# Placing input terms through the TensorEngine for some states of image 0 as well as the last image, with the transposes, reads and issue order this needs

A Trainium2 kernel in raw Bass, reviewed for correctness before it was run.

## The reference

~~~python
import numpy as np
import jax
import jax.numpy as jnp
def _softmax(x, axis=-1):
    return jax.nn.softmax(x, axis=axis)
def _gelu(x):
    return jax.nn.gelu(x, approximate=True)
def _silu(x):
    return jax.nn.silu(x)
def _sigmoid(x):
    return jax.nn.sigmoid(x)
def _layernorm(x, axis=-1, eps=1e-05):
    m = jnp.mean(x, axis=axis, keepdims=True)
    v = jnp.var(x, axis=axis, keepdims=True)
    return (x - m) / jnp.sqrt(v + eps)
def _scatter_add(tgt, idx, src, axis=0):
    return tgt.at[idx].add(src)
def _segment_sum(src, seg, n):
    return jax.ops.segment_sum(src, seg, n)
kernel_name = 'mk_vit_tower_postln_d1_tok_img256_r4_55465c'
def setup_inputs(seed: int=0):
    np.random.seed(seed)
    _w = jnp.asarray
    def _rec_inputs():
        import jax
        import jax.numpy as jnp
        _rk = jax.random.key(seed)
        x = 7.22013e-05 + 1.00017 * jax.random.normal(jax.random.fold_in(_rk, 1), (4, 1, 1024, 64), jnp.float32)
        return x
    x = _rec_inputs()
    def _L0_tok_setup():
        import jax, jax.numpy as jnp
        import numpy as np
        T, D_IN, D_INT, D_OUT, B = (1024, 64, 64, 64, 8)
        key = jax.random.key(seed)
        ks = jax.random.split(key, 12)
        s_in = 1.0 / np.sqrt(D_IN)
        s_int = 1.0 / np.sqrt(D_INT)
        return {'x_batched': jax.random.normal(ks[0], (B, 1, T, D_IN), dtype=jnp.float32), 'd_gamma_batched': jax.random.uniform(ks[1], (T, T), dtype=jnp.float32), 'Wq': jax.random.uniform(ks[2], (D_IN, D_INT), jnp.float32, -s_in, s_in), 'bq': jax.random.uniform(ks[3], (D_INT,), jnp.float32, -s_in, s_in), 'Wk': jax.random.uniform(ks[4], (D_IN, D_INT), jnp.float32, -s_in, s_in), 'bk': jax.random.uniform(ks[5], (D_INT,), jnp.float32, -s_in, s_in), 'Wv': jax.random.uniform(ks[6], (D_IN, D_INT), jnp.float32, -s_in, s_in), 'bv': jax.random.uniform(ks[7], (D_INT,), jnp.float32, -s_in, s_in), 'Wo': jax.random.uniform(ks[8], (D_INT, D_OUT), jnp.float32, -s_int, s_int), 'bo': jax.random.uniform(ks[9], (D_OUT,), jnp.float32, -s_int, s_int), 'prelu_a': jnp.float32(0.25)}
    _L0_tok_all = _L0_tok_setup()
    _L0_tok_in = {k: v for k, v in _L0_tok_all.items() if k in ('d_gamma_batched', 'Wq', 'bq', 'Wk', 'bk', 'Wv', 'bv', 'Wo', 'bo', 'prelu_a')}
    del _L0_tok_all
    def _L0_attn_setup():
        import jax, jax.numpy as jnp
        import numpy as np
        B, T, D = (4, 1024, 64)
        EXPAND, D_STATE = (2, 16)
        INNER = D * EXPAND
        key = jax.random.key(seed)
        ks = jax.random.split(key, 8)
        s = 0.02
        return {'x': jax.random.normal(ks[0], (B, T, D), jnp.float32), 'W_in': jax.random.normal(ks[1], (D, 2 * INNER), jnp.float32) * s, 'b_in': jnp.zeros((2 * INNER,), jnp.float32), 'W_conv': jax.random.normal(ks[2], (INNER, INNER), jnp.float32) * s, 'b_conv': jnp.zeros((INNER,), jnp.float32), 'A_log': jax.random.normal(ks[3], (INNER, D_STATE), jnp.float32) * 0.01, 'W_bc': jax.random.normal(ks[4], (INNER, 2 * D_STATE), jnp.float32) * s, 'b_bc': jnp.zeros((2 * D_STATE,), jnp.float32), 'W_dt': jax.random.normal(ks[5], (INNER, INNER), jnp.float32) * s, 'b_dt': jnp.zeros((INNER,), jnp.float32), 'W_out': jax.random.normal(ks[6], (INNER, D), jnp.float32) * s, 'b_out': jnp.zeros((D,), jnp.float32)}
    _L0_attn_all = _L0_attn_setup()
    _L0_attn_in = {k: v for k, v in _L0_attn_all.items() if k in ('W_in', 'b_in', 'W_conv', 'b_conv', 'A_log', 'W_bc', 'b_bc', 'W_dt', 'b_dt', 'W_out', 'b_out')}
    del _L0_attn_all
    def _L0_ffn_setup():
        import jax, jax.numpy as jnp
        import numpy as np
        B, T, IN_DIM = (64, 64, 64)
        HID, OUT_DIM = (128, 64)
        N_LAYERS, N_EXPERTS, N_SHARED = (2, 16, 1)
        key = jax.random.key(seed)
        ks = jax.random.split(key, 10)
        s = 0.02
        x = jax.random.normal(ks[0], (B, T, IN_DIM), dtype=jnp.float32)
        route_id = jax.random.randint(ks[1], (B,), 0, N_EXPERTS)
        Wi = jax.random.normal(ks[2], (HID, IN_DIM), dtype=jnp.float32) * s
        bi = jnp.zeros((HID,), dtype=jnp.float32)
        Wr = jax.random.normal(ks[3], (N_LAYERS, N_EXPERTS, HID, HID), dtype=jnp.float32) * s
        br = jax.random.normal(ks[4], (N_LAYERS, N_EXPERTS, HID), dtype=jnp.float32) * s
        Ws = jax.random.normal(ks[5], (N_LAYERS, N_SHARED, HID, HID), dtype=jnp.float32) * s
        bs = jax.random.normal(ks[6], (N_LAYERS, N_SHARED, HID), dtype=jnp.float32) * s
        Wo = jax.random.normal(ks[7], (OUT_DIM, HID), dtype=jnp.float32) * s
        bo = jnp.zeros((OUT_DIM,), dtype=jnp.float32)
        return {'x': x, 'route_id': route_id, 'Wi': Wi, 'bi': bi, 'Wr': Wr, 'br': br, 'Ws': Ws, 'bs': bs, 'Wo': Wo, 'bo': bo}
    _L0_ffn_all = _L0_ffn_setup()
    _L0_ffn_in = {k: v for k, v in _L0_ffn_all.items() if k in ('route_id', 'Wi', 'bi', 'Wr', 'br', 'Ws', 'bs', 'Wo', 'bo')}
    del _L0_ffn_all
    return {'x': x, 'L0_tok_d_gamma_batched': _L0_tok_in['d_gamma_batched'], 'L0_tok_Wq': _L0_tok_in['Wq'], 'L0_tok_bq': _L0_tok_in['bq'], 'L0_tok_Wk': _L0_tok_in['Wk'], 'L0_tok_bk': _L0_tok_in['bk'], 'L0_tok_Wv': _L0_tok_in['Wv'], 'L0_tok_bv': _L0_tok_in['bv'], 'L0_tok_Wo': _L0_tok_in['Wo'], 'L0_tok_bo': _L0_tok_in['bo'], 'L0_tok_prelu_a': _L0_tok_in['prelu_a'], 'L0_attn_W_in': _L0_attn_in['W_in'], 'L0_attn_b_in': _L0_attn_in['b_in'], 'L0_attn_W_conv': _L0_attn_in['W_conv'], 'L0_attn_b_conv': _L0_attn_in['b_conv'], 'L0_attn_A_log': _L0_attn_in['A_log'], 'L0_attn_W_bc': _L0_attn_in['W_bc'], 'L0_attn_b_bc': _L0_attn_in['b_bc'], 'L0_attn_W_dt': _L0_attn_in['W_dt'], 'L0_attn_b_dt': _L0_attn_in['b_dt'], 'L0_attn_W_out': _L0_attn_in['W_out'], 'L0_attn_b_out': _L0_attn_in['b_out'], 'L0_ffn_route_id': _L0_ffn_in['route_id'], 'L0_ffn_Wi': _L0_ffn_in['Wi'], 'L0_ffn_bi': _L0_ffn_in['bi'], 'L0_ffn_Wr': _L0_ffn_in['Wr'], 'L0_ffn_br': _L0_ffn_in['br'], 'L0_ffn_Ws': _L0_ffn_in['Ws'], 'L0_ffn_bs': _L0_ffn_in['bs'], 'L0_ffn_Wo': _L0_ffn_in['Wo'], 'L0_ffn_bo': _L0_ffn_in['bo']}
def reference(x, L0_tok_d_gamma_batched, L0_tok_Wq, L0_tok_bq, L0_tok_Wk, L0_tok_bk, L0_tok_Wv, L0_tok_bv, L0_tok_Wo, L0_tok_bo, L0_tok_prelu_a, L0_attn_W_in, L0_attn_b_in, L0_attn_W_conv, L0_attn_b_conv, L0_attn_A_log, L0_attn_W_bc, L0_attn_b_bc, L0_attn_W_dt, L0_attn_b_dt, L0_attn_W_out, L0_attn_b_out, L0_ffn_route_id, L0_ffn_Wi, L0_ffn_bi, L0_ffn_Wr, L0_ffn_br, L0_ffn_Ws, L0_ffn_bs, L0_ffn_Wo, L0_ffn_bo):
    import jax
    import jax.numpy as jnp
    def _L0_tok_ref(x_batched, d_gamma_batched, Wq, bq, Wk, bk, Wv, bv, Wo, bo, prelu_a):
        import jax, jax.numpy as jnp
        import numpy as np
        T, D_IN, D_INT, D_OUT, B = (1024, 64, 64, 64, 8)
        x = x_batched.reshape(x_batched.shape[0], T, D_IN)
        q = x @ Wq + bq
        k = x @ Wk + bk
        v = x @ Wv + bv
        scores = jnp.einsum('btd,bsd->bts', q, k)
        retained = jnp.einsum('bts,bsd->btd', d_gamma_batched * scores, v)
        y = retained @ Wo + bo
        out = jnp.where(y >= 0, y, prelu_a * y)
        return out
    def _L0_attn_ref(x, W_in, b_in, W_conv, b_conv, A_log, W_bc, b_bc, W_dt, b_dt, W_out, b_out):
        import jax, jax.numpy as jnp
        import numpy as np
        B, T, D = (4, 1024, 64)
        EXPAND, D_STATE = (2, 16)
        INNER = D * EXPAND
        x_proj = x @ W_in + b_in
        x_main, x_gate = jnp.split(x_proj, 2, axis=-1)
        x_conv = jax.nn.silu(x_main @ W_conv + b_conv)
        A = -jnp.exp(A_log)
        x_bc = x_conv @ W_bc + b_bc
        B_proj, C_proj = jnp.split(x_bc, 2, axis=-1)
        dt = jax.nn.softplus(x_conv @ W_dt + b_dt)
        def scan_step(h, inputs):
            x_t, dt_t, B_t, C_t = inputs
            A_bar = jnp.exp(dt_t[..., None] * A)
            B_bar = dt_t[..., None] * B_t[:, None, :]
            h_new = A_bar * h + B_bar * x_t[..., None]
            y_t = (h_new * C_t[:, None, :]).sum(axis=-1)
            return (h_new, y_t)
        tm = lambda a: jnp.swapaxes(a, 0, 1)
        h0 = jnp.zeros((x.shape[0], INNER, D_STATE), x_conv.dtype)
        _, y_seq = jax.lax.scan(scan_step, h0, (tm(x_conv), tm(dt), tm(B_proj), tm(C_proj)))
        y = jnp.swapaxes(y_seq, 0, 1)
        y = y * jax.nn.silu(x_gate)
        return y @ W_out + b_out
    def _L0_ffn_ref(x, route_id, Wi, bi, Wr, br, Ws, bs, Wo, bo):
        import jax, jax.numpy as jnp
        import numpy as np
        B, T, IN_DIM = (64, 64, 64)
        HID, OUT_DIM = (128, 64)
        N_LAYERS, N_EXPERTS, N_SHARED = (2, 16, 1)
        flat = x.reshape(-1, x.shape[-1])
        n_tok = flat.shape[0]
        route = jnp.repeat(route_id, n_tok // route_id.shape[0])
        h = jax.nn.relu(flat @ Wi.T + bi)
        n_layers, n_experts = (Wr.shape[0], Wr.shape[1])
        for l in range(n_layers):
            shared = (jnp.einsum('nd,shd->snh', h, Ws[l]) + bs[l][:, None, :]).mean(axis=0)
            routed = jnp.zeros_like(h)
            for e in range(n_experts):
                ye = h @ Wr[l, e].T + br[l, e]
                routed = routed + jnp.where((route == e)[:, None], ye, 0.0)
            h = jax.nn.relu(shared + routed + h)
        out = h @ Wo.T + bo
        return out.reshape(*x.shape[:-1], out.shape[-1])
    h = _L0_tok_ref(x, L0_tok_d_gamma_batched, L0_tok_Wq, L0_tok_bq, L0_tok_Wk, L0_tok_bk, L0_tok_Wv, L0_tok_bv, L0_tok_Wo, L0_tok_bo, L0_tok_prelu_a)
    h = _layernorm(h + _L0_attn_ref(h, L0_attn_W_in, L0_attn_b_in, L0_attn_W_conv, L0_attn_b_conv, L0_attn_A_log, L0_attn_W_bc, L0_attn_b_bc, L0_attn_W_dt, L0_attn_b_dt, L0_attn_W_out, L0_attn_b_out), axis=-1)
    h = _layernorm(h + _L0_ffn_ref(h, L0_ffn_route_id, L0_ffn_Wi, L0_ffn_bi, L0_ffn_Wr, L0_ffn_br, L0_ffn_Ws, L0_ffn_bs, L0_ffn_Wo, L0_ffn_bo), axis=-1)
    return h
_drawn_inputs = setup_inputs
def setup_inputs(seed=0):
    import zlib
    import numpy as np
    out = dict(_drawn_inputs(seed))
    spreads = {'L0_attn_b_in': (0.0, 0.8),
     'L0_attn_b_conv': (0.0, 0.8),
     'L0_attn_b_bc': (0.0, 0.8),
     'L0_attn_b_dt': (0.0, 0.8),
     'L0_attn_b_out': (0.0, 2.0),
     'L0_ffn_bi': (0.0, 0.498),
     'L0_ffn_bo': (0.0, 0.1)}
    factors = {'L0_tok_bo': 8.0,
     'L0_attn_W_in': 4.143,
     'L0_attn_W_conv': 5.052,
     'L0_attn_A_log': 27.121,
     'L0_attn_W_bc': 4.727,
     'L0_attn_W_dt': 8.0,
     'L0_attn_W_out': 4.169,
     'L0_ffn_Wi': 2.729,
     'L0_ffn_Wr': 7.148,
     'L0_ffn_br': 8.0,
     'L0_ffn_Ws': 7.238,
     'L0_ffn_bs': 8.0}
    for name, (base, spread) in spreads.items():
        noise = np.random.default_rng([zlib.crc32(name.encode()), seed]).standard_normal(out[name].shape)
        drawn = base * np.exp(spread * noise) if base else spread * noise
        out[name] = jnp.asarray(drawn.astype(out[name].dtype))
    for name, factor in factors.items():
        out[name] = (out[name] * factor).astype(out[name].dtype)
    return out
~~~

## The kernel before

This version failed with a data race:

~~~text
RaceCondition: Single-core race (core 0)
WRITE(ub) without proper synchronization with prior op WRITE(ub) which is Pool instruction #91, but this WRITE is only synchronized with Pool instructions through #88.
Prior Instruction I-3791 :  PL TensorTensor wait:S[half_scans_done]>=90 out=[dt.float32@ub_set+512:[[3072, 128], [1, 512]]] in=[dt.float32@u_set+1024:[[2048, 128], [1, 512]], dt.float32@b_row_set+1024:[[3072, 128], [1, 512]]] op=AluOpType.mult  update:S[half_ub_by_gpsimd_ready]++1
Current Instruction I-3798 :  PL TensorTensor wait:S[half_scans_done]>=90 out=[dt.float32@ub_set+512:[[3072, 128], [1, 512]]] in=[dt.float32@u_set+1024:[[2048, 128], [1, 512]], dt.float32@b_row_set+1536:[[3072, 128], [1, 512]]] op=AluOpType.mult  update:S[half_ub_by_gpsimd_ready]++1
~~~

Parts that the change does not touch are left out, as marked.

~~~python
from collections import namedtuple
from contextlib import ExitStack
import concourse.bass as bass
from concourse import mybir
F32 = mybir.dt.float32
BF16 = mybir.dt.bfloat16
I32 = mybir.dt.int32
ALU = mybir.AluOpType
ACT = mybir.ActivationFunctionType
AX = mybir.AxisListType
P = 128
IMAGES = 4
T = 1024
D = 64
INNER = 128
STATES = 16
HID = 128
EXPERTS = 16
LAYERS = 2
HALF = T // 2
TILES = T // P
GROUPS = 64
GROUPS_IMG = GROUPS // IMAGES
GROUP = T // GROUPS_IMG
STEPS = STATES
EPS = 1e-5
SPLIT = (IMAGES - 1,)
Job = namedtuple("Job", "image state first halves at")
JOBS = []
for _b in range(IMAGES):
    for _first in (0, HALF) if _b in SPLIT else (0,):
        for _s in range(STATES):
            _halves = 1 if _b in SPLIT else 2
            JOBS.append(Job(_b, _s, _first, _halves, JOBS[-1].at + JOBS[-1].halves if JOBS else 0))
TOTAL = 2 * STATES * IMAGES
JOB_OF = {job.at + i: q for q, job in enumerate(JOBS) for i in range(job.halves)}
PLACED_STATES = {IMAGES - 1: (2, 4, 6, 8, 10, 12, 14)}
PLACED_JOBS = [q for q, job in enumerate(JOBS) if job.state in PLACED_STATES.get(job.image, ())]
VECTOR_JOBS = [q for q, job in enumerate(JOBS) if job.state in ((0, 4, 8, 10, 14) if job.image not in SPLIT else (0, 5, 11))]
KEPT_JOBS = sorted(VECTOR_JOBS + PLACED_JOBS)
GPSIMD_JOBS = [q for q in range(len(JOBS)) if q not in KEPT_JOBS]
LAST_JOB = len(JOBS) - 1
FIRST_WORK_USES, WORK_USES = 12, 22
SIDE_BC, SIDE_Q, SIDE_K0, SIDE_V, SIDE_K1 = range(5)
SIDE_USES = 5
SIDE_AT = {11: SIDE_Q, 12: SIDE_K0, 13: SIDE_V, 14: SIDE_K1}
USE_YT, USE_OUT1, USE_VAR1, USE_F0, USE_L1, USE_L2, USE_OUT2, USE_VAR2, USE_ROWS = 0, 2, 3, 4, 6, 8, 10, 11, 12
TAIL_USES = 13
TAIL_SETUP = 3
EARLY, LATE = 0, 1
RESIDUAL, REST, WHOLE = range(3)
TAIL_FILL = {
    (2, EARLY): ((USE_YT, WHOLE),), (2, LATE): ((USE_YT + 1, WHOLE),), (3, LATE): ((USE_OUT1, RESIDUAL),),
    (4, LATE): ((USE_OUT1, REST),), (5, LATE): ((USE_VAR1, WHOLE),), (6, LATE): ((USE_F0, WHOLE),),
    (7, LATE): ((USE_F0 + 1, WHOLE),), (8, LATE): ((USE_L1, WHOLE),), (9, LATE): ((USE_L1 + 1, WHOLE),),
    (11, LATE): ((USE_L2, WHOLE),), (12, LATE): ((USE_L2 + 1, WHOLE),), (13, LATE): ((USE_OUT2, RESIDUAL),),
    (14, LATE): ((USE_OUT2, REST),), (15, LATE): ((USE_VAR2, WHOLE),), (17, EARLY): ((USE_ROWS, WHOLE),),
}
ACT_TAIL = {4: USE_OUT1, 5: USE_VAR1, 6: USE_F0, 7: USE_F0 + 1, 14: USE_OUT2, 15: USE_VAR2, 17: USE_ROWS}
DVE_TAIL = {2: USE_YT, 3: USE_YT + 1, 6: USE_VAR1, 8: USE_L1, 11: USE_L1 + 1, 12: USE_L2, 13: USE_L2 + 1, 16: USE_VAR2}
TAIL_FROM = {
    USE_OUT1: (USE_YT, USE_YT + 1), USE_L1: (USE_F0,), USE_L1 + 1: (USE_F0 + 1,), USE_L2: (USE_L1,),
    USE_L2 + 1: (USE_L1 + 1,), USE_OUT2: (USE_L2, USE_L2 + 1),
}
ALONE = IMAGES - 1
LAST_STEPS = 19
TAIL_AT = (2, 3, 4, 5, 6, 7, 9, 10, 12, 13, 14, 15, 17, 18, 19, 20, 21, 22, 23)
RELUS = (USE_L1, USE_L1 + 1, USE_L2, USE_L2 + 1)
HALF_PE = {20: "y", 21: "out1", 22: "var1", 24: "f", 25: "layer1", 27: "layer2", 28: "out2", 29: "var2", 31: "rows"}
HALF_ACT = {20: "y", 22: "square1", 23: "log1", 24: "f", 26: "layer1", 28: "layer2", 29: "square2", 30: "log2", 31: "rows"}
HALF_DVE = {21: "y", 23: "var1", 30: "var2"}
FULL_Y, FULL_OUT1, FULL_VAR1, FULL_F, FULL_L1, FULL_L2, FULL_OUT2, FULL_VAR2, FULL_ROWS = 1, 3, 4, 5, 7, 9, 11, 12, 13
F_YG, F_IN, F_L1, F_L2 = 1, 2, 3, 4
WARM_FROM, WARM_TO = 2, 20
BIAS_ROWS = 96
BIAS_STEPS = 6
PACK = [
    ("w_q", D), ("w_k", P), ("wvb", P), ("wo_tok", D), ("w_main_t", 2 * D), ("w_conv", INNER), ("b_main", 1),
    ("b_conv", 1), ("bo_tok", 1), ("prelu_a", 1), ("eps", 1), ("a_log", STATES),
    ("ident", P), ("w_gate", INNER), ("b_gate", 1), ("w_bc", 2 * STATES), ("b_bc", 1),
    ("w_dt", INNER), ("b_dt", 1), ("w_out_t", INNER), ("b_out", 1), ("w_i", HID), ("b_i", 1),
    ("w_o_t", HID), ("b_o", 1), ("centre", P), ("average", P), ("biases", LAYERS * HID), ("w_s", LAYERS * HID), ("expert", 1), ("always", 1),
]
PACK_AT = {}
PACK_COLS = 0
for _name, _cols in PACK:
    PACK_AT[_name] = (PACK_COLS, _cols)
    PACK_COLS += _cols
PACK_FIRST = PACK_AT["ident"][0]
def vit_layer(nc, xT, gammaT, packed, routed_w, route, out):
    with ExitStack() as ctx:
        def sb(name, shape, dt=F32):
            return ctx.enter_context(nc.sbuf_tensor(name, shape, dt))
        def ps(name, shape):
            return ctx.enter_context(nc.psum_tensor(name, shape, F32))
        def sem(name):
            return ctx.enter_context(nc.semaphore(name))
        pack = sb("pack", [P, PACK_COLS])
        gam = sb("gam", [P, TILES, T])
        expert_w = sb("expert_w", [P, LAYERS, EXPERTS + 1, HID])
        group_w = sb("group_w", [P, GROUPS_IMG, LAYERS, HID])
        wvo = sb("wvo", [P, D])
        w_mc = sb("w_mc", [P, INNER])
        b_mc = sb("b_mc", [P, 1])
        neg_a = sb("neg_a", [P, STATES])
        neg_ba = sb("neg_ba", [P, 2])
        route_i = sb("route_i", [BIAS_ROWS, GROUPS], I32)
        route_f = sb("route_f", [BIAS_ROWS, GROUPS])
        route_eq = sb("route_eq", [BIAS_ROWS, GROUPS])
        onehot = sb("onehot", [BIAS_ROWS, GROUPS], BF16)
        bias_w = sb("bias_w", [BIAS_ROWS, LAYERS * HID], BF16)
        route_ok = sb("route_ok", [1, 2, GROUPS])
        route_x = sb("route_x", [1, GROUPS], I32)
        w_out_c = sb("w_out_c", [P, D])
        w_o_c = sb("w_o_c", [P, D])
        b_c = sb("b_c", [P, 2])
        x_in = sb("x_in", [P, T])
# ... lines 118 to 156 left out
        bc_dram = nc.dram_tensor("bc_dram", (IMAGES, 2 * STATES, T), F32, kind="Internal").ap()
# ... lines 158 to 231 left out
        PHASES = range(-1, IMAGES + 2)
        def parts(p, n):
            k = STEPS * p + n
            if 0 <= p < IMAGES and p in SPLIT:
                return [(2 * k, 2 * k + 1), (2 * k + 1, 2 * k + 2)]
            return [(2 * k, 2 * k + 2)]
# ... lines 238 to 246 left out
        def step_of(p, n):
            head = p + 1 if p + 1 < IMAGES else None
            following = p + 2 if p + 2 < IMAGES else None
            return head, following, STEPS * p + n
        def scanned(k):
            return 0 <= k < STEPS * IMAGES
        def end_of(q):
            return JOBS[q].at + JOBS[q].halves
        def begun(low, high):
            return [q for q, job in enumerate(JOBS) if low <= job.at < high]
        def ended(low, high):
# ... lines 258 to 270 left out
        def placed_made(q):
            return sum(JOBS[s].halves for s in PLACED_JOBS if s < q)
        def placed_left(q):
            earlier = [s for s in PLACED_JOBS if s < q and (JOBS[q].halves == 2 or JOBS[s].halves == 2
                                                            or placed_made(s) % 2 == placed_made(q) % 2)]
            return placed_made(earlier[-1]) + JOBS[earlier[-1]].halves if earlier else 0
        def order_of_placed(b):
            return sorted(PLACED_STATES).index(b)
        def job_with(made, jobs, piece):
            return [q for q in jobs if made(q) <= piece < made(q) + JOBS[q].halves][0]
# ... lines 281 to 284 left out
        def b_loads(k):
            return 16 * sum(s % 3 == k % 3 and any(q not in PLACED_JOBS for q in begun(2 * s, 2 * s + 2)) for s in range(k + 1))
        def ring(at, halves):
            return slice(at % 6 * HALF, (at % 6 + halves) * HALF)
# ... lines 289 to 324 left out
        def _(sp):
# ... lines 326 to 345 left out
            def load_b(k):
# ... lines 347 to 349 left out
                if k >= 3:
                    for q in begun(2 * (k - 3), 2 * (k - 2)):
                        if q not in PLACED_JOBS:
                            sp.wait_ge(*ub_made(q))
                wanted = [q for q in begun(2 * k, 2 * k + 2) if q not in PLACED_JOBS]
                if b in SPLIT and len(wanted) == 1:
                    job = JOBS[wanted[0]]
# ... lines 357 to 373 left out
            for p in PHASES:
                for n in range(STEPS):
# ... lines 376 to 383 left out
                    if scanned(k + 2):
                        load_c(k + 2)
                    if n == STEPS - 1 and p + 3 < IMAGES:
                        if head == 0:
                            sp.wait_ge(next_full, 4)
# ... lines 389 to 419 left out
        def _(pe):
# ... lines 421 to 528 left out
            def states_out(q):
# ... lines 530 to 532 left out
                else:
                    pe.wait_ge(hc_ready, end_of(q))
                if job.state == 0 and job.image:
                    pe.wait_ge(y_read, job.image)
                for c in range(job.halves * TILES // 2):
                    at, to = job.at % 6 * HALF + c * P, job.first + c * P
# ... lines 539 to 552 left out
            def transpose_u(b):
# ... lines 554 to 556 left out
                for i in range(2):
# ... lines 558 to 568 left out
                    mm.then_inc(u_t_full, 1)
            def place_terms(q):
                job = JOBS[q]
                pe.wait_ge(term_ready, placed_made(q) + job.halves)
                pe.wait_ge(scan_done, job.at + job.halves - 2)
                rows_sb = placed_rows[job.image][placed_made(q) % 2]
                for c in range(job.halves * TILES // 2):
                    at = two_banks(job.at, job.halves).start + c * P
# ... lines 577 to 666 left out
                        pe.wait_ge(scan_done, TOTAL)
                        pe.wait_ge(tail_read, TAIL_SETUP + TAIL_USES * ALONE)
                    for i, bank in enumerate((bank_a, bank_b)):
                        pe.wait_ge(half_y_read[g], 1 + i)
                        for c in range(TILES // 4):
                            at = g * HALF + i * HALF // 2 + c * P
                            mm = nc.tensor.transpose(bank[:, c * P:(c + 1) * P], y_t[:, at:at + P], ident)
                        mm.then_inc(full, 1)
                if part == "out1":
                    for i in range(2):
                        pe.wait_ge(half_f_ready[g][i], F_YG)
                        mm = nc.tensor.matmul(bank_c[D * i:D * i + D, chunk(0)], w_out_c[:, :], half_f[g][:, chunk(i)],
                                              start=False, stop=True, skip_group_check=True)
                    mm.then_inc(full, 1)
                if part == "var1":
                    pe.wait_ge(half_sq[g], 1)
                    nc.tensor.matmul(bank_a[:, chunk(0)], const("average"), half_q[g], start=True, stop=True)\
                        .then_inc(full, 1)
                if part == "f":
                    pe.wait_ge(half_out[g], 1)
                    for i, bank in enumerate((bank_a, bank_b)):
                        nc.tensor.matmul(bank[:, chunk(0)], const("w_i", D, D * i), half_h1[g][D * i:D * i + D, :],
                                         start=True, stop=True).then_inc(full, 1)
                if part == "layer1":
                    half_layer(g, 0, 0, bank_a, chunk(0))
                    half_layer(g, 0, 1, bank_b, chunk(0))
                    nc.tensor.matmul(bank_c[:, chunk(0)], const("centre"), half_h1[g], start=True, stop=False,
                                     skip_group_check=True)
                if part == "layer2":
                    half_layer(g, 1, 0, bank_a, chunk(1))
                    half_layer(g, 1, 1, bank_b, chunk(1))
                if part == "out2":
                    for i in range(2):
                        pe.wait_ge(half_f_ready[g][i], F_L2)
                        mm = nc.tensor.matmul(bank_c[D * i:D * i + D, chunk(0)], w_o_c[:, :], half_f[g][:, chunk(i)],
                                              start=False, stop=True, skip_group_check=True)
                    mm.then_inc(full, 1)
                if part == "var2":
                    pe.wait_ge(half_sq[g], 2)
                    nc.tensor.matmul(bank_b[:, chunk(0)], const("average"), half_q[g], start=True, stop=True)\
                        .then_inc(full, 1)
                if part == "rows":
                    pe.wait_ge(half_out[g], 2)
                    for c in range(TILES // 4):
                        mm = nc.tensor.transpose(bank_a[:, c * P:(c + 1) * P], half_y[g][:, c * P:(c + 1) * P], ident)
                    mm.then_inc(full, 1)
            def centred_weights():
                pe.wait_ge(tail_read, 2)
                pe.wait_ge(s_pack2, 16)
                centre64 = const("centre", D)[:, 0:D]
                nc.tensor.matmul(tail[:, 128:192], const("w_out_t", D), centre64, start=True, stop=True)
                nc.tensor.matmul(tail[:, 192:256], const("w_o_t", D), centre64, start=True, stop=True)
                nc.tensor.matmul(tail[:, 256:257], const("centre"), const("b_out"), start=True, stop=True)
                mm = nc.tensor.matmul(tail[:, 257:258], const("centre"), const("b_o"), start=True, stop=True)
                mm.then_inc(tail_full, 1)
            first_projections()
            scores(0, 0)
            first_values()
            folded_weights()
            for p in range(-1, IMAGES):
                for n in range(STEPS):
                    head, following, k = step_of(p, n)
                    for b, m in last_steps(p, n, 0):
                        last_part(b, m, EARLY)
                    if head is not None and n + 1 < TILES:
                        scores(head, n + 1)
                    if head is not None and n < TILES:
                        retention(head, n)
                    for i, (start, end) in enumerate(parts(p, n)):
                        if i:
                            for b, m in last_steps(p, n, i):
                                last_part(b, m, EARLY)
                        if p == ALONE and WARM_FROM <= 2 * n + i < WARM_TO:
                            if 2 * n + i == WARM_FROM:
                                pe.wait_ge(u_t_read, 2 * order_of_placed(ALONE) + 2)
                            keep_warm(work[:, HALF:T], 1)
                        if p == ALONE and 2 * n + i >= 24:
                            if 2 * n + i == 24:
                                pe.wait_ge(tail_read, TAIL_SETUP + TAIL_USES * ALONE)
                            keep_warm(tail, 1)
                        for q in begun(start + 1, end + 1) if p == ALONE else begun(start + 2, end + 2):
                            if q in PLACED_JOBS and (p == ALONE or JOBS[q].image == 0):
                                place_terms(q)
                        for q in ended(start - 4, end - 4):
                            states_out(q)
                        if p == ALONE:
                            for b, m in last_steps(p, n, i):
                                last_part(b, m, LATE)
                            if 2 * n + i in HALF_PE:
                                if HALF_PE[2 * n + i] == "y":
                                    half_residual(0, half_banks(0)[2])
                                half_tail(0, HALF_PE[2 * n + i])
                    if head is not None and n == 9:
                        conv_product(head)
                    if head is not None and n == 10:
                        from_xc(head)
                    if head == ALONE and n == 11:
                        transpose_bc(ALONE)
                    if head == ALONE and n == 14:
                        transpose_u(ALONE)
                    if head == 0 and n == 11:
                        next_projections()
                    if following is not None and head > 0 and n in SIDE_AT:
                        side_projection(head, SIDE_AT[n])
                    if following is not None and n == STEPS - 1:
                        scores(following, 0)
                    if p != ALONE:
                        for b, m in last_steps(p, n, 0):
                            last_part(b, m, LATE)
                    if head is not None and n == 9:
                        gate_product(head)
                    if p == -1 and n == 8:
                        centred_weights()
                        keep_warm(slot, 2)
            def end_of_program():
                half_residual(1, half_banks(1)[2])
                for q in ended(TOTAL - 4, TOTAL - 2):
                    states_out(q)
                pe.wait_ge(scan_done, TOTAL)
                keep_warm(slot, 1)
                for q in ended(TOTAL - 2, TOTAL):
                    states_out(q)
                keep_warm(slot, 1)
                half_tail(1, "y")
                keep_warm(slot, 1)
                half_tail(1, "out1")
                keep_warm(slot, 1)
                half_tail(1, "var1")
                keep_warm(slot, 3)
                half_tail(1, "f")
                keep_warm(slot, 1)
                half_tail(1, "layer1")
                half_tail(1, "layer2")
                keep_warm(slot, 1)
                half_tail(1, "out2")
                keep_warm(slot, 1)
                half_tail(1, "var2")
                keep_warm(slot, 3)
                half_tail(1, "rows")
            end_of_program()
        @block.scalar
        def _(act):
            act.dma_start(pack[:, 0:PACK_FIRST], packed[:, 0:PACK_FIRST]).then_inc(s_pack, 16)
            act.dma_start(pack[:, PACK_FIRST:], packed[:, PACK_FIRST:]).then_inc(s_pack2, 16)
            act.preload_act_table_set("natural_log_exp_and_others")
            act.dma_start(route_i[:, :], route.partition_broadcast(BIAS_ROWS)).then_inc(s_route, 16)
            act.wait_ge(s_pack, 16)
            nc.scalar.activation(neg_a[:, :], const("a_log"), ACT.Exp).then_inc(s_ea, 1)
            at = PACK_AT["bo_tok"][0]
            nc.scalar.activation(neg_ba[:, :], pack[:, at:at + 2], ACT.Copy, scale=-1.0).then_inc(s_neg, 1)
            def decay_exp(q, target, columns):
                job = JOBS[q]
                if job.state == 0 and job.first == 0:
                    act.wait_ge(delta_ready, 2 * job.image + 2)
                    if job.image == 0:
                        act.wait_ge(s_na, 1)
                op = nc.scalar.activation(target, delta[:, job.image % 2, columns], ACT.Exp,
                                          scale=neg_a[:, job.state:job.state + 1])
                op.then_inc(decay_ready, (columns.stop - columns.start) // HALF)
            def own_decay(q):
                made, halves = kept_made(q), JOBS[q].halves
                if made >= 2:
                    act.wait_ge(scan_done, end_of(job_with(kept_made, KEPT_JOBS, made + halves - 3)))
                decay_exp(q, decay_own[:, two_banks(made, halves)], tokens(q))
            def fill_slot(q):
                job = JOBS[q]
                if on_vector(q) and job.state == 0 and job.first == 0:
                    act.wait_ge(u_ready, job.image + 1)
                if q == 0:
                    act.wait_ge(next_read, 3)
                in_halves = job.halves == 2 and q > 0 and halved(q - 1)
                for at, halves in ((job.at, 1), (job.at + 1, 1)) if in_halves else ((job.at, job.halves),):
                    if at + halves > 2:
                        act.wait_ge(scan_done, at + halves - 2)
                    first = job.first + (at - job.at) * HALF
                    columns = slice(first, first + halves * HALF)
                    if on_vector(q):
                        nc.scalar.activation(slot[:, two_banks(at, halves)], u[:, job.image % 2, columns], ACT.Copy)\
                            .then_inc(u_copied, halves)
                    else:
                        decay_exp(q, slot[:, two_banks(at, halves)], columns)
            def read_bc_t(b):
                act.wait_ge(bc_t_full, order_of_placed(b) + 1)
                source = acc_r if b == ALONE else tail
                nc.scalar.activation(bc_t[b][:, 0:2 * P], source[:, 0:2 * P], ACT.Copy).then_inc(bc_t_read, 1)
            def read_u_t(b):
                before = 2 * order_of_placed(b)
                for i in range(2):
# ... lines 855 to 858 left out
            def scale_terms(q):
                job, made = JOBS[q], placed_made(q)
                if job.image == ALONE and made == placed_made(PLACED_JOBS[0]) or q == PLACED_JOBS[0] or \
                        JOBS[PLACED_JOBS[PLACED_JOBS.index(q) - 1]].image != job.image:
                    act.wait_ge(u_t_read, 2 * order_of_placed(job.image) + 2)
                    act.wait_ge(bc_t_read, order_of_placed(job.image) + 1)
                if placed_left(q):
                    act.wait_ge(term_placed, placed_left(q))
                rows_sb = placed_rows[job.image][made % 2]
                for c in range(job.halves * TILES // 2):
                    token = job.first // P + c
                    at = token % 2 * P + 2 * STATES * (token // 2) + job.state
                    op = nc.scalar.activation(rows_sb[:, c * P:(c + 1) * P], u_t[job.image][:, token * P:(token + 1) * P],
                                              ACT.Identity, scale=bc_t[job.image][:, at:at + 1])
                op.then_inc(term_ready, job.halves)
            def first_evictions():
# ... lines 875 to 965 left out
            def half_tail(g, part):
                bank_a, bank_b, bank_c = half_banks(g)
                full = half_full[g]
                if part == "y":
                    act.wait_ge(hc_used, 2 * STEPS * ALONE + STATES * (g + 1))
                    if g == 0:
                        act.wait_ge(*tail_filled(ALONE - 1, USE_YT + 1))
                    for i in range(2):
                        columns = slice(g * HALF + i * HALF // 2, g * HALF + (i + 1) * HALF // 2)
                        nc.scalar.activation(y_t[:, columns], acc_y[:, columns], ACT.Copy).then_inc(half_y_read[g], 1)
                if part in ("square1", "square2"):
                    second = part == "square2"
                    act.wait_ge(full, FULL_OUT2 if second else FULL_OUT1)
                    nc.scalar.activation(half_q[g], bank_c[:, chunk(0)], ACT.Square, bias=b_c[:, second:second + 1])\
                        .then_inc(half_sq[g], 1)
                    if second:
                        act.wait_ge(half_out[g], 1)
                    nc.scalar.activation(half_x[g], bank_c[:, chunk(0)], ACT.Identity, bias=b_c[:, second:second + 1])\
                        .then_inc(half_x_ready[g], 1)
                if part in ("log1", "log2"):
                    second = part == "log2"
                    bank = bank_b if second else bank_a
                    act.wait_ge(full, FULL_VAR2 if second else FULL_VAR1)
                    nc.scalar.activation(bank[:, chunk(0)], bank[:, chunk(0)], ACT.Ln, bias=const("eps"))\
                        .then_inc(half_log[g], 1)
                    act.wait_ge(half_log[g], 3 if second else 1)
                    nc.scalar.activation(bank[:, chunk(0)], bank[:, chunk(0)], ACT.Exp, scale=-0.5)\
                        .then_inc(half_log[g], 1)
                if part == "f":
                    for i, bank in enumerate((bank_a, bank_b)):
                        if g == 0 or i == 0:
                            act.wait_ge(full, FULL_F + i)
                            nc.scalar.activation(half_f[g][:, chunk(i)], bank[:, chunk(0)], ACT.Relu, bias=const("b_i"))\
                                .then_inc(half_f_ready[g][i], 1)
                if part in ("layer1", "layer2"):
                    second = part == "layer2"
                    for i, bank in enumerate((bank_a, bank_b)):
                        if g == 0 or i == 1:
                            act.wait_ge(full, (FULL_L2 if second else FULL_L1) + i)
                            nc.scalar.activation(half_f[g][:, chunk(i)], bank[:, chunk(second)], ACT.Relu)\
                                .then_inc(half_f_ready[g][i], 1)
                if part == "rows":
                    act.wait_ge(full, FULL_ROWS)
                    nc.scalar.activation(half_res[g], bank_a[:, chunk(0)], ACT.Copy).then_inc(half_rows[g], 1)
            first_evictions()
            for p in PHASES:
                for n in range(STEPS):
                    head, following, k = step_of(p, n)
                    if head is not None and n == 9:
                        convolution(head)
                    for i, (start, end) in enumerate(parts(p, n)):
                        for q in begun(start + 2, end + 2):
                            if q not in PLACED_JOBS:
                                fill_slot(q)
                        if i == 0 and head is not None:
                            if n == 7:
                                prelu_parts(head)
                            if n == 9:
                                gates(head)
                                if head == 0:
                                    side_eviction(head, SIDE_BC)
                                act.preload_act_table_set("natural_log_exp_and_others")
                            if n == 10:
                                if head > 0:
                                    side_eviction(head, SIDE_BC)
                                softplus_parts(head)
                            if n == 11:
                                softplus_curve(head)
                        if i == 0 and following is not None and head > 0 and n in SIDE_AT:
                            side_eviction(head, SIDE_AT[n])
                        for b, m in last_steps(p, n, i):
                            last_part(b, m)
                        if p == ALONE and 2 * n + i in HALF_ACT:
                            half_tail(0, HALF_ACT[2 * n + i])
                        for q in range(len(JOBS)):
                            if own_limit(start) <= JOBS[q].at < own_limit(end) and q in KEPT_JOBS:
                                own_decay(q)
                                if q in PLACED_JOBS:
                                    scale_terms(q)
                    if head == ALONE and n == 12:
                        read_bc_t(ALONE)
                    if head == ALONE and n == 15:
                        read_u_t(ALONE)
                    if head is not None and n == 8:
                        act.preload_act_table_set("silu_and_others")
            def end_of_program():
                half_tail(1, "y")
                half_tail(1, "square1")
                half_tail(1, "log1")
                half_tail(1, "f")
                half_tail(1, "layer1")
                half_tail(1, "layer2")
                half_tail(1, "square2")
                half_tail(1, "log2")
                half_tail(1, "rows")
            end_of_program()
        @block.gpsimd
        def _(pool):
            def combine_weights():
                pool.wait_ge(s_pack2, 16)
                for layer in range(LAYERS):
                    at = PACK_AT["w_s"][0] + layer * HID
                    nc.gpsimd.tensor_tensor(expert_w[:, layer, EXPERTS, :], pack[:, at:at + HID], ident, ALU.add)\
                        .then_inc(s_ws, 1)
                pool.wait_ge(s_ws, 2)
                pool.wait_ge(s_rw, 16)
                for layer in range(LAYERS):
                    w = expert_w[:, layer, 0:EXPERTS, :]
                    nc.gpsimd.tensor_tensor(w, w, expert_w[:, layer, EXPERTS, :].unsqueeze(1)
                                            .broadcast_to([P, EXPERTS, HID]), ALU.add).then_inc(s_cw, 1)
                pool.wait_ge(s_cw, 2)
                pool.sem_inc(s_cw, 1)
            def drive(q):
                job, made = JOBS[q], gpsimd_made(q)
                k = job.at // 2
                if job.state == 1 and job.first == 0:
                    pool.wait_ge(u_ready, job.image + 1)
                pool.wait_ge(b_loaded[k % 3], b_loads(k))
                if made + job.halves > 6:
                    pool.wait_ge(scan_done, end_of(job_with(gpsimd_made, GPSIMD_JOBS, made + job.halves - 7)))
                nc.gpsimd.tensor_tensor(ub[:, ring(made, job.halves)], u[:, job.image % 2, tokens(q)],
                                        b_row[:, ring(job.at, job.halves)], ALU.mult).then_inc(ub_ready, job.halves)
            def weigh(q):
                job = JOBS[q]
                k, here = job.at // 2, ring(job.at, job.halves)
                pool.wait_ge(scan_done, end_of(q))
                pool.wait_ge(c_loaded[k % 3], 16 * (k // 3 + 1))
                if end_of(q) > 6:
                    pool.wait_ge(hc_used, end_of(q) - 6)
                nc.gpsimd.tensor_tensor(hc[:, here], h[:, here], c_row[:, here], ALU.mult).then_inc(hc_ready, job.halves)
            combine_weights()
            for p in PHASES:
                for n in range(STEPS):
                    for start, end in parts(p, n):
                        for q in ended(start - 2, end - 2):
                            if q != LAST_JOB:
                                weigh(q)
                        for q in begun(start + 2, end + 2):
                            if not on_vector(q):
                                drive(q)
        @block.vector
        def _(dve):
            nc.vector.memset(kT[:, 0:2 * INNER], 0.0).then_inc(s_mc0, 1)
            nc.vector.memset(x_in[D:P, :], 0.0).then_inc(s_ones, 1)
            dve.wait_ge(s_ones, 1)
            nc.vector.memset(x_in[D:D + 1, :], 1.0).then_inc(s_ones, 1)
            dve.wait_ge(tail_full, 1)
            nc.vector.tensor_copy(wvo[:, :], tail[:, 0:D]).then_inc(s_wvo, 1)
            dve.wait_ge(s_wvo, 1)
            dve.sem_inc(tail_read, 1)
            dve.wait_ge(s_ea, 1)
            nc.vector.tensor_scalar(neg_a[:, :], neg_a[:, :], -1.0, None, ALU.mult).then_inc(s_na, 1)
            dve.wait_ge(first_full, 3)
            nc.vector.tensor_copy(kT[:, HALF:T], work[:, HALF:T]).then_inc(first_read2, 1)
            def folded_weights():
                dve.wait_ge(tail_full, 2)
                dve.wait_ge(s_pack, 16)
                nc.vector.tensor_copy(w_mc[:, :], tail[:, 192:192 + INNER]).then_inc(s_wvo, 1)
                nc.vector.tensor_tensor(b_mc[:, :], tail[:, 320:321], const("b_conv"), ALU.add).then_inc(s_wvo, 1)
                dve.wait_ge(s_wvo, 3)
                dve.sem_inc(tail_read, 1)
            def next_evictions(uses):
                for use in uses:
                    dve.wait_ge(next_full, use + 1)
# ... lines 1130 to 1298 left out
            for p in PHASES:
                for n in range(STEPS):
# ... lines 1301 to 1305 left out
                    if p == -1 and n == 1:
                        folded_weights()
                    for i, (start, end) in enumerate(parts(p, n)):
                        for q in ended(start, end):
                            if q:
                                scan_job(q)
# ... lines 1312 to 1342 left out
def kernel(**inputs):
# ... lines 1344 to 1397 left out
    arrays = {
        "xT": np.ascontiguousarray(a["x"].reshape(IMAGES, T, D).transpose(0, 2, 1)),
        "gammaT": np.ascontiguousarray(tok["d_gamma_batched"].T),
        "packed": packed,
# ... lines 1402 to 1405 left out
    args = [nc.dram_tensor(name, v.shape, mybir.dt.from_np(v.dtype), kind="ExternalInput").ap()
            for name, v in arrays.items()]
    out = nc.dram_tensor("out", (IMAGES, T, D), F32, kind="ExternalOutput").ap()
# ... lines 1409 to 1412 left out
~~~

## The change

The change moves the input term of states 3, 5 and 7 of image 0 off GpSimd. ScalarE scales rows of the transposed u by columns of the transposed B, and the TensorEngine places the result straight into the PSUM slot that the scan reads. The transposes of B/C and u for image 0 are issued during the head phase; ScalarE reads B/C back in step 11 of that phase and u at the end of step 0 of phase 0. In phase 0 `place_terms` now follows `states_out`, so that finished states leave before the TensorEngine waits for a free slot.

~~~diff
--- before.py
+++ after.py
@@ -33,9 +33,9 @@
             _halves = 1 if _b in SPLIT else 2
             JOBS.append(Job(_b, _s, _first, _halves, JOBS[-1].at + JOBS[-1].halves if JOBS else 0))
 TOTAL = 2 * STATES * IMAGES
 JOB_OF = {job.at + i: q for q, job in enumerate(JOBS) for i in range(job.halves)}
-PLACED_STATES = {IMAGES - 1: (2, 4, 6, 8, 10, 12, 14)}
+PLACED_STATES = {0: (3, 5, 7), IMAGES - 1: (2, 4, 6, 8, 10, 12, 14)}
 PLACED_JOBS = [q for q, job in enumerate(JOBS) if job.state in PLACED_STATES.get(job.image, ())]
 VECTOR_JOBS = [q for q, job in enumerate(JOBS) if job.state in ((0, 4, 8, 10, 14) if job.image not in SPLIT else (0, 5, 11))]
 KEPT_JOBS = sorted(VECTOR_JOBS + PLACED_JOBS)
 GPSIMD_JOBS = [q for q in range(len(JOBS)) if q not in KEPT_JOBS]
@@ -743,13 +743,18 @@
                         if p == ALONE and 2 * n + i >= 24:
                             if 2 * n + i == 24:
                                 pe.wait_ge(tail_read, TAIL_SETUP + TAIL_USES * ALONE)
                             keep_warm(tail, 1)
-                        for q in begun(start + 1, end + 1) if p == ALONE else begun(start + 2, end + 2):
-                            if q in PLACED_JOBS and (p == ALONE or JOBS[q].image == 0):
-                                place_terms(q)
+                        if p == ALONE:
+                            for q in begun(start + 1, end + 1):
+                                if q in PLACED_JOBS:
+                                    place_terms(q)
                         for q in ended(start - 4, end - 4):
                             states_out(q)
+                        if p == 0:
+                            for q in begun(start + 2, end + 2):
+                                if q in PLACED_JOBS:
+                                    place_terms(q)
                         if p == ALONE:
                             for b, m in last_steps(p, n, i):
                                 last_part(b, m, LATE)
                             if 2 * n + i in HALF_PE:
@@ -763,8 +768,12 @@
                     if head == ALONE and n == 11:
                         transpose_bc(ALONE)
                     if head == ALONE and n == 14:
                         transpose_u(ALONE)
+                    if head == 0 and n == 10:
+                        transpose_bc(0)
+                    if head == 0 and n == 13:
+                        transpose_u(0)
                     if head == 0 and n == 11:
                         next_projections()
                     if following is not None and head > 0 and n in SIDE_AT:
                         side_projection(head, SIDE_AT[n])
@@ -1045,8 +1054,12 @@
                     if head == ALONE and n == 12:
                         read_bc_t(ALONE)
                     if head == ALONE and n == 15:
                         read_u_t(ALONE)
+                    if head == 0 and n == 11:
+                        read_bc_t(0)
+                    if p == 0 and n == 0:
+                        read_u_t(0)
                     if head is not None and n == 8:
                         act.preload_act_table_set("silu_and_others")
             def end_of_program():
                 half_tail(1, "y")
~~~

## The check

The check is the build for the chip, then a run in the instruction-level simulator with its race detector on. The run must end, and the outputs must be finite and agree with the reference within bounds. The ways it can end:

A. it passes
B. a data race: two accesses to the same memory (SBUF, PSUM or DRAM) that nothing orders, a PSUM bank conflict among them
C. a semaphore race: a wait that different increments can meet, or an increment or clear that is not ordered with a wait and can change what the wait sees
D. deadlock or hang: instructions wait on each other for ever, whether the build finds the cycle, the simulator stops, or the run times out
E. NaN or inf turns up in an output or on the way
F. wrong values: finite, but they differ from the reference by more than the check allows
G. a read of memory that was never written or still holds another tile's data, or an access out of bounds
H. the build refuses the kernel: no space, an operand or instruction that the hardware rules do not allow, or a check of the builder such as low-precision accumulation
I. the chip stops the program with an error

## The review, before the run

**GpSimd and `ub` (least trusted).** The earlier race message decodes exactly. `b_row_set+1024` is half 2 of the six-half ring, and `u_set+1024` is image 3. The prior write is therefore the job at 98, state 2 of image 3, which is a placed job. The current write has `b_row_set+1536`, the job at 99, state 3.

In that version `gpsimd_made` is 66 for state 1 and 67 for both state 2 and state 3, because state 2 is not in `GPSIMD_JOBS`. 67 % 6 = 1 gives `ub_set+512` for both. Piece 67+1-7 = 61 belongs to state 12 of image 2, which ends at 90, the printed wait. So Pool drives placed jobs: `if not on_vector(q): drive(q)` lets them through. The message shows that `on_vector` is false for them.

The diff touches neither that loop nor `on_vector`. It adds three more placed jobs, much earlier in the run.

**Image 0 traced.** Vector states are 0, 4, 8, 10, 14 and placed states are 3, 5, 7, so GpSimd owns 1, 2, 6, 9 and so on. The Pool order is drive(1), weigh(0), drive(2), weigh(1), drive(3), weigh(2), weigh(3), drive(5).
- drive(1) has made = 0 and drive(2) has made = 2.
- drive(3) and drive(5) both have made = 4, so both write `ub[:, ring(4, 2)]`, halves 4 and 5. drive(6) has made = 4 too.
- 4+2 is not above 6, so `drive` takes no `scan_done` wait.

Between drive(3) and drive(5), weigh(3) waits `scan_done` >= 8 and `hc_used` >= 2. Scan 3 takes its term from the placed PSUM slot. The latest drive known behind these waits is drive(2), through scan 2. `hc_used` >= 2 reaches back only to weigh(0). No wait covers drive(3). This is the same write-after-write on `ub`, about 90 half scans earlier.

**`b_row`.** drive(3) also reads ring(6, 2), halves 0 and 1. `load_b(3)` loads nothing because `wanted` is empty, and `b_loads(3)` is only 16, so it reads state 0's rows. `load_b(6)` rewrites those halves and skips the `ub_made` wait under `if q not in PLACED_JOBS`. Depending on how far ahead SP runs, this may be reported first. It is a data race as well.

**`ub_ready` counts.** Each stray drive adds 2. Scan 6 needs 6 and can be released by drive(3), so values would be wrong too if the run went on.

**TensorE order in phase 0.** `place_terms(3)` runs at k = 2 after `states_out(0)` and after that step's scores and retention. It waits `scan_done` >= 6, which jobs 0 to 2 supply. Issuing `states_out` first also gives weigh(3) its `hc_used` >= 2. No cycle is visible.

**ScalarE order.** `scale_terms(3)` needs `u_t_read` >= 2 from `read_u_t(0)`, at the end of phase 0 step 0. Job 3 is at 6, so this is safe while `own_limit` leads by no more than 4. That function is not shown.

**Transposes.** `transpose_bc(0)` follows `from_xc(0)` at n = 10 and is read from `tail` at n = 11, after the `centred_weights` use at n = 8. The guards are in omitted lines. `transpose_u(0)` at n = 13 is read only in phase 0. If its banks are also needed by `scores(1, 0)` at n = 15, a stall is conceivable.

**Counting.** `order_of_placed` becomes 0 for image 0 and 1 for the last image. ScalarE's waits on `u_t_read` and `bc_t_read` scale with it, and so does the TensorEngine's wait on `u_t_read` ahead of `keep_warm`.

**Shapes.** `placed_rows`, `bc_t` and `u_t` are indexed by image. They should follow `PLACED_STATES`, but their allocation is hidden, so a small build risk remains. Numerics bring nothing new beyond the last image's path.

Chances: A 2%, B 86%, C 2%, D 4%, E 0.5%, F 1%, G 1%, H 3%, I 0.5%.

Forecast: B

## The result

The version failed with a data race.

~~~text
RaceCondition: Single-core race (core 0)
WRITE(ln_x) without proper synchronization with prior op READ(ln_x) which is DVE instruction #38, but this WRITE is only synchronized with DVE instructions through #35.
Prior Instruction I-4155 : DVE TensorCopy wait:S[biases_split]>=2 out=[dt.bfloat16@bias_w_set+8192:[[256, 32], [1, 256]]] in=[dt.float32@ln_x_set+16384:[[512, 32], [1, 256]]]  update:S[biases_split]++1
Current Instruction I-2955 : ACT Activation wait:S[transposed_bc_full]>=1 out=[dt.float32@ln_x_set:[[512, 128], [1, 256]]] in=[dt.float32@tail_set:[[512, 128], [1, 256]], 0, 1, 0] func=ActivationFunctionType.Copy  update:S[transposed_bc_read]++1
~~~

## The repair

A later version passed the same check. Against the failing version:

~~~diff
--- before.py
+++ after.py
@@ -850,18 +850,20 @@
                     first = job.first + (at - job.at) * HALF
                     columns = slice(first, first + halves * HALF)
                     if on_vector(q):
                         nc.scalar.activation(slot[:, two_banks(at, halves)], u[:, job.image % 2, columns], ACT.Copy)\
                             .then_inc(u_copied, halves)
                     else:
                         decay_exp(q, slot[:, two_banks(at, halves)], columns)
             def read_bc_t(b):
                 act.wait_ge(bc_t_full, order_of_placed(b) + 1)
+                if b == 0:
+                    act.wait_ge(s_bias, BIAS_STEPS)
                 source = acc_r if b == ALONE else tail
                 nc.scalar.activation(bc_t[b][:, 0:2 * P], source[:, 0:2 * P], ACT.Copy).then_inc(bc_t_read, 1)
             def read_u_t(b):
                 before = 2 * order_of_placed(b)
                 for i in range(2):
                     columns = slice(i * HALF, (i + 1) * HALF)
                     act.wait_ge(u_t_full, before + i + 1)
                     source = work[:, columns] if b == ALONE else tail[:, :]
                     nc.scalar.activation(u_t[b][:, columns], source, ACT.Copy).then_inc(u_t_read, 1)
@@ -1016,18 +1018,20 @@
                 if part == "rows":
                     act.wait_ge(full, FULL_ROWS)
                     nc.scalar.activation(half_res[g], bank_a[:, chunk(0)], ACT.Copy).then_inc(half_rows[g], 1)
             first_evictions()
             for p in PHASES:
                 for n in range(STEPS):
                     head, following, k = step_of(p, n)
                     if head is not None and n == 9:
                         convolution(head)
+                    if head == ALONE and n == 15:
+                        read_u_t(ALONE)
                     for i, (start, end) in enumerate(parts(p, n)):
                         for q in begun(start + 2, end + 2):
                             if q not in PLACED_JOBS:
                                 fill_slot(q)
                         if i == 0 and head is not None:
                             if n == 7:
                                 prelu_parts(head)
                             if n == 9:
                                 gates(head)
@@ -1047,20 +1051,18 @@
                         if p == ALONE and 2 * n + i in HALF_ACT:
                             half_tail(0, HALF_ACT[2 * n + i])
                         for q in range(len(JOBS)):
                             if own_limit(start) <= JOBS[q].at < own_limit(end) and q in KEPT_JOBS:
                                 own_decay(q)
                                 if q in PLACED_JOBS:
                                     scale_terms(q)
                     if head == ALONE and n == 12:
                         read_bc_t(ALONE)
-                    if head == ALONE and n == 15:
-                        read_u_t(ALONE)
                     if head == 0 and n == 11:
                         read_bc_t(0)
                     if p == 0 and n == 0:
                         read_u_t(0)
                     if head is not None and n == 8:
                         act.preload_act_table_set("silu_and_others")
             def end_of_program():
                 half_tail(1, "y")
                 half_tail(1, "square1")
@@ -1108,19 +1110,19 @@
                 nc.gpsimd.tensor_tensor(hc[:, here], h[:, here], c_row[:, here], ALU.mult).then_inc(hc_ready, job.halves)
             combine_weights()
             for p in PHASES:
                 for n in range(STEPS):
                     for start, end in parts(p, n):
                         for q in ended(start - 2, end - 2):
                             if q != LAST_JOB:
                                 weigh(q)
                         for q in begun(start + 2, end + 2):
-                            if not on_vector(q):
+                            if q in GPSIMD_JOBS:
                                 drive(q)
         @block.vector
         def _(dve):
             nc.vector.memset(kT[:, 0:2 * INNER], 0.0).then_inc(s_mc0, 1)
             nc.vector.memset(x_in[D:P, :], 0.0).then_inc(s_ones, 1)
             dve.wait_ge(s_ones, 1)
             nc.vector.memset(x_in[D:D + 1, :], 1.0).then_inc(s_ones, 1)
             dve.wait_ge(tail_full, 1)
             nc.vector.tensor_copy(wvo[:, :], tail[:, 0:D]).then_inc(s_wvo, 1)
~~~

## Which parts matter

Each of these was run through the same check:

- only the part of the repair at lines 859 to 859 (from `source = acc_r if b == ALONE else tail`) of the failing version: failed with a data race ("RaceCondition: Single-core race (core 0) / WRITE(b_row) without proper synchronization with prior op READ(b_row) which is Pool instruction #14, but this WRITE is only synchronized with Pool instructions through #13. The current op is SDMA packets on HWDGE queue of SP (qSPDynamicHW) engines 0,1,2,3,4,5,6,7,8,9,10,11,12,13,14,15 (#25 on engine 0). / Prior Instruction I-3589 :  PL TensorTensor out=[dt.float32@ub_set+2048:[[3072, 128], [1, 1024]]] in=[dt.float32@u_set:[[2048, 128], [1, 1024]], dt.float32@b_row_set:[[3072, 128], [1, 1024]]] op=AluOpType.mult ")
- the repair without its part at lines 1025 to 1025 (from `for i, (start, end) in enumerate(parts(p, n)):`) of the failing version: deadlocked ("DeadlockException: Deadlock detected! / simulate(): machine quiescent with 5 timeline(s) still parked — deadlock: /   core 0 I-1131: parked on SemWait { wait: SyncWait { sync_type: semaphore, id: 180, ant_name: Some("half_ub_by_vector_ready"), wait_mode: sem_ge_imm, wait_value: Some(32), wait_reg: None }, receive_overhead_ns: 0 }")
- the repair without its part at lines 1056 to 1057 (from `if head == ALONE and n == 15:`) of the failing version: failed with a data race ("RaceCondition: Single-core race (core 0) / WRITE(kT) without proper synchronization with prior op READ(kT) which is Activation instruction #215, but this WRITE is only synchronized with Activation instructions through #212. / Prior Instruction I-3338 : ACT Activation wait:S[halves_of_scaled_terms_in_psum]>=6 out=[dt.float32@q2_set:[[512, 128], [1, 128]]] in=[dt.float32@kT_set:[[1024, 128], [1, 128]], 0, dt.float32@x_in_set+2:[[1024, 128], [1, 1]], 0] func=ActivationFunctionType.Identity ")
- the repair without its part at lines 1117 to 1117 (from `if not on_vector(q):`) of the failing version: failed with a data race ("RaceCondition: Single-core race (core 0) / WRITE(b_row) without proper synchronization with prior op READ(b_row) which is Pool instruction #14, but this WRITE is only synchronized with Pool instructions through #13. The current op is SDMA packets on HWDGE queue of SP (qSPDynamicHW) engines 0,1,2,3,4,5,6,7,8,9,10,11,12,13,14,15 (#25 on engine 0). / Prior Instruction I-3589 :  PL TensorTensor out=[dt.float32@ub_set+2048:[[3072, 128], [1, 1024]]] in=[dt.float32@u_set:[[2048, 128], [1, 1024]], dt.float32@b_row_set:[[3072, 128], [1, 1024]]] op=AluOpType.mult ")
- only the part of the repair at lines 1025 to 1025 (from `for i, (start, end) in enumerate(parts(p, n)):`) of the failing version: failed with a data race, as before
- only the part of the repair at lines 1056 to 1057 (from `if head == ALONE and n == 15:`) of the failing version: failed with a data race, as before

## Why

**The reported race.** The current instruction is `read_bc_t(0)`, which the change calls at `if head == 0 and n == 11`. It waits for `transposed_bc_full` >= 1, which is `order_of_placed(0) + 1`. It copies `tail[:, 0:256]` into `bc_t[0][:, 0:2 * P]`, and the message shows that this memory is `ln_x`, 128 partitions by 256 columns.

The prior instruction is a VectorE copy that counts on `biases_split`. It reads `ln_x_set+16384`. Rows are 512 elements, so that is partitions 32 to 63, columns 0 to 255, all inside the area ScalarE overwrites. `ln_x` thus serves as scratch for splitting the biases during set-up, and as `bc_t[0]`.

The only wait in `read_bc_t` is `act.wait_ge(bc_t_full, order_of_placed(b) + 1)`. It says the source in `tail` is ready and nothing about the destination. The known chain reaches VectorE #35, while the read is #38. This is an unordered write after read.

**What removes it.** `if b == 0: act.wait_ge(s_bias, BIAS_STEPS)` makes ScalarE wait for all six steps of the split. With only this part, the `ln_x` report is gone and a later race appears. It adds a real order, so it is a cure. That `s_bias` is the semaphore printed as `biases_split` is inferred.

**The second fault.** That later race is on `b_row`, against a Pool multiply that reads halves 0 and 1 and writes `ub_set+2048`.
- Job 3 (image 0, state 3, at 6) has `gpsimd_made` = 4, so `ring(4, 2)` starts at 2048 and `ring(6, 2)` at 0.
- Job 6 gives the same addresses, but the instruction number picks job 3. In the run before the change, the job at 98 was the 86th Pool multiply or add (4 + 34 drives + 47 weighs come before it) and was printed as #91. With the same offset of five, `drive(3)`, the ninth, is #14.
- `load_b(6)` rewrites these halves and skips its wait because job 3 is in `PLACED_JOBS`.

Pool should never have driven that job. `if q in GPSIMD_JOBS` takes placed jobs off Pool. The repair without this line fails with the same `b_row` race, so the line is needed.

**The moved read.** `read_u_t(ALONE)` moves from the end of step 15 to before that step's parts. Each half of the move alone on the failing version leaves the first race as before, so the move plays no part in it.
- The repair without the added call deadlocks. That leaves no `read_u_t(ALONE)`, so `u_t_read` stays at image 0's 2, while image 3's `scale_terms` needs 2 * 1 + 2 = 4.
- The repair without the deletion reads twice and races on `kT`. The prior reader there has scale `x_in_set+2` and wait >= 6: state 2, token 0 of image 3, after image 0's 3 * 2 placed halves.

The writer of `kT` is not printed. If it is the second read, then that `scale_terms` stands in ScalarE's order before the old end-of-step read. In the failing version ScalarE would then wait for a count that only its own later read supplies. That deadlock would lie behind the two races. A version with the other two parts and no move at all was not run.

**Not settled.** The lines that allocate `bc_t`, split the biases and define `own_limit` are left out. No run shows the repair without the `s_bias` wait. Nor does any run of this version or its parts show whether image 0's doubled `ub` write would be reported by itself; the run before the change reported that kind of race for image 3.

## On a chip

It could do harm: the Trainium skill's page "Trainium Architecture — The Big Picture" says the engines run in parallel and are ordered only through semaphores, so a ScalarE copy that arrives early would put B/C values into the biases VectorE is still splitting, and `bias_w` would be wrong. In the simulated run the read came first, so whether the chip's timing would ever reverse the two is not shown.

## The review in hindsight

The letter was right, but the race it traced was not the one reported first. The Pool trace was sound: "`load_b(6)` rewrites those halves and skips the `ub_made` wait" is the race that the run with only the `s_bias` wait then reports, and the repair changes the loop the review named.

The step that missed the first fault is "is read from `tail` at n = 11, after the `centred_weights` use at n = 8. The guards are in omitted lines." It checked only the source of the copy and never asked what `bc_t[0]` held before. That `bc_t[0]` lies in `ln_x`, and that the bias split reads `ln_x`, stands in lines left out, so the collision itself could not be read off.

What was visible is that `read_bc_t` has one wait, on its source, and that the change runs it in the set-up phase for the first time. `scale_terms` in the same block waits on `term_placed` before it reuses its rows. That contrast deserved a line among the doubts.

The ScalarE check also followed image 0 only. It did not ask whether image 3's `scale_terms` could precede `read_u_t(ALONE)`, which supplies the last two of the four counts it needs. That order is older than the change: before it, the same read supplied both of the two counts needed. The answer depends on `own_limit`, which is left out.

## What to carry to other kernels

When work moves off one engine, test that engine's loop against the exact set it still owns, and look for other waits that skip the moved items. The check stops at the first race, so a confirmed race elsewhere does not mean the rest of the change is clean.
